# A change to a kernel

A Trainium2 kernel in raw Bass for eight cores. Each change is traced through the code before it is run; then its result is given, and at the end why.

## The inputs

From the reference program:

~~~python
kernel_name = 'mk_adaln_d1_jaxref_r8_7ec6e3'
~~~

The reference program's inputs, by name, type and shape, before any split over the cores:

~~~text
L0_attn_hidden_states: float32 [4, 1024, 256]
L0_attn_W_qkv: float32 [256, 8192]
L0_attn_W_z: float32 [256, 4096]
L0_attn_W_b: float32 [256, 32]
L0_attn_W_a: float32 [256, 32]
L0_attn_conv_w: float32 [8192, 4]
L0_attn_conv_b: float32 [8192]
L0_attn_dt_bias: float32 [32]
L0_attn_A_log: float32 [32]
L0_attn_norm_gamma: float32 [128]
L0_attn_W_out: float32 [4096, 256]
L0_ffn_w_gate_up: float32 [2048, 256]
L0_ffn_w_down: float32 [256, 1024]
L0_c: float32 [4, 256]
L0_wmod: float32 [256, 1536]
~~~

## The kernel

This version passes the check below. Parts that the changes do not touch are left out, as marked.

~~~python
from contextlib import ExitStack
from typing import NamedTuple
import numpy as np
import concourse.bass as bass
from concourse import mybir
F32 = mybir.dt.float32
BF16 = mybir.dt.bfloat16
ALU = mybir.AluOpType
ACT = mybir.ActivationFunctionType
CORES = 8
P = 128
BATCH, SEQ, D = 4, 1024, 256
KH, VH = 16, 32
C = 128
NC = 4
TOK = C * NC
HALVES = SEQ // TOK
NCC = HALVES * NC
KD = D // P
KEY_DIM = KH * P
CONV_K = 4
TAIL = CONV_K - 1
INTER = 1024
NI = INTER // P
NU = 2 * NC
BL = 32
NBL = C // BL
SB = 16
NSB = C // SB
SOLVE_OPS = 2 * (SB - 1)
# ... lines 31 to 36 stand in the diff
VEC = (0, 1, 3, 4)
ITEMS = HALVES * KH
POOL_SETUP = 16
WC = KD * 2 * P + 2 * D
class Item(NamedTuple):
    n: int
    @property
    def full(self):
        return self.n % HALVES == 1
    @property
    def f(self):
        return self.n // HALVES
    @property
    def k(self):
        return self.n // HALVES
    @property
    def p(self):
        return self.n % 2
    @property
    def w(self):
        return self.f % 2
    @property
    def r(self):
        return self.n % RING
    @property
    def l(self):
        return self.n % 3
    @property
    def m(self):
        return self.n // 2
    @property
    def half(self):
        return self.n % HALVES
    @property
    def first(self):
        return 0 if self.full else 1
    def before(self, of_prefix, of_full):
        return of_prefix * (self.n - self.f) + of_full * self.f
    def part(self, i):
        return self.before(3, 4) + i - self.first + 1
    def tap(self, i, j):
        return self.before(9, 12) + 3 * (i - self.first) + j
def adaln_block(nc, x, has_prefix, w_qkv, w_ba_in, w_c, conv_in, dt_bias, a_log, gamma, w_gu, w_down, cond, w_mod, out):
    ctx = ExitStack()
    def sb(name, shape, dt=F32):
        return ctx.enter_context(nc.sbuf_tensor(name, shape, dt))
    def sem(name):
        return ctx.enter_context(nc.semaphore(name))
    def need(eng, sem, value):
        if value > 0:
            eng.wait_ge(sem, value)
    with ctx:
        mask_incl = sb("mask_incl", [P, P])
        mask_after = sb("mask_after", [P, P])
        ident = sb("ident", [P, P])
# ... lines 92 to 97 left out
        conv_par = sb("conv_par", [P, KH, 4, 5])
        w_ba = sb("w_ba", [P, KD, 2 * VH])
        dt_b = sb("dt_b", [P, VH])
        neg_exp_a = sb("neg_exp_a", [P, VH])
# ... lines 102 to 107 left out
        ht = [sb(f"ht{t}", [P, KD, TOK]) for t in range(HALVES)]
        stats = sb("stats", [P, NCC + NC, 6])
        mean_var = sb("mean_var", [P, NCC + NC, 2])
        rstd = sb("rstd", [P, NCC + NC])
        table = sb("table", [P, 5, NCC, VH])
        states = sb("states", [P, KH, 2 * P])
        tails = sb("tails", [P, KH, 4, TAIL])
# ... lines 115 to 118 left out
        qt = [sb(f"qt{r}", [P, TOK]) for r in range(RING)]
        kt = [sb(f"kt{r}", [P, TOK]) for r in range(RING)]
        ktok = [sb(f"ktok{r}", [P, NC, P]) for r in range(RING)]
        pt = [sb(f"pt{r}", [P, NU, C]) for r in range(RING)]
        vs_all = sb("vs", [P, RING, NU, P])
        vs = [vs_all[:, r, :, :] for r in range(RING)]
        sca = [sb(f"sca{r}", [P, 8 * NC]) for r in range(RING)]
        lt = [sb(f"lt{l}", [P, NU, C]) for l in range(3)]
# ... lines 127 to 133 stand in the diff
        vt = sb("vt", [P, 2, TOK])
        ff_th = vt
        dec = sb("dec", [P, NU, C])
        kkm = sb("kkm", [P, NC, C])
        kqm = sb("kqm", [P, NC, C])
        ss = sb("ss", [P, 2 * NC])
        sums = sb("sums", [P, 2 * NC])
        rs = sb("rs", [P, 2 * NC])
        rk2 = sb("rk2", [P, 3 * NC])
        solve_tmp = sb("solve_tmp", [NU * NSB, SB * SB // 4 + SB])
        l_diag = sb("l_diag", [P, NU, C])
        t16t_diag = sb("t16t_diag", [P, NU, C])
# ... lines 146 to 157 left out
        sg = sb("sg", [P, NC, 2 * P])
        ob = sb("ob", [P, 2, 2 * P])
        ssq = sb("ssq", [P, 2, 2])
        rr = sb("rr", [P, 2, 2])
        gt = sb("gt", [P, 2, P])
        got = sb("got", [P, 2, P])
        def flat(t):
            return t[:, :, :].rearrange("p a b -> p (a b)")
# ... lines 166 to 172 stand in the diff
        wgu_t = flat(cv_th).rearrange("p (k o) -> p k o", k=KD)
        wd_t = flat(raw)[:, 0:NI * D].rearrange("p (i d) -> p i d", i=NI)
        cond_rows = tmpq
        gate_sign = flat(lt[2])[:, 0:2 * D].rearrange("p (g d) -> p g d", g=2)
        au, th_b = (flat(lt[2])[:, 512 + i * NCC * VH:512 + (i + 1) * NCC * VH].rearrange("p (c h) -> p c h", c=NCC)
                    for i in range(2))
        a_abs, a_exp = (flat(kqm)[:, i * NCC * VH:(i + 1) * NCC * VH].rearrange("p (c h) -> p c h", c=NCC) for i in range(2))
# ... lines 180 to 185 stand in the diff
        X, Q, V, J = R = [ctx.enter_context(nc.psum_tensor(name, [P, 512], F32)) for name in ("x_", "q_", "v_", "j_")]
        names = """pool_setup in_small in_cond in_wmod in_x0 in_x1 in_x1_again in_ffn in_conv scratch_zero bank_zero
# ... lines 188 to 196 stand in the diff
        t16_ready q0_done q0_ready t32_done t32_ready
        mdiag t64_diag q1_done q1_ready m12_done t21_done m12_ready t21_ready q2_done q2_ready m2_done minv_ready
        s_masked ks_done qs_done r_ready tq_ready w_done ue_ready u_ready su_done pu_done s_upd o_ready
# ... lines 200 to 205 stand in the diff
            for t in range(ITEMS + 5):
                slot(*(item(t - stage) for stage in range(6)))
        def full(item):
            return item is not None and item.full
        def unit(h, c):
            return h * NC + c
        def scalar_of(a, which, c, h):
            return table[:, which, a.half * NC + c, 2 * a.k + h:2 * a.k + h + 1]
        block = ctx.enter_context(nc.Block())
        @block.sync
        def _(sp):
# ... lines 217 to 224 left out
            sp.dma_start(dt_b[:, :], dt_bias.rearrange("(a h) -> a h", a=1).to_broadcast([P, VH])).then_inc(S["in_small"], 16)
            sp.dma_start(neg_exp_a[:, :], a_log.rearrange("(a h) -> a h", a=1).to_broadcast([P, VH])).then_inc(S["in_small"], 16)
            def load_wa(a):
                need(sp, S["proj_done"], (a.n - 1) * 4)
                sp.dma_start(wa[a.p][:, :, :], w_qkv[a.k]).then_inc(wa_in[a.p], 16)
            load_wa(Item(0))
            sp.dma_start(conv_par[:, :, :, :], conv_in).then_inc(S["in_conv"], 16)
            sp.wait_ge(S["pool_setup"], POOL_SETUP)
            sp.dma_start(t_scr, minv[0][0:NU * NBL, :, :].rearrange("p u i -> p (u i)")).then_inc(S["scratch_zero"], 16)
            sp.wait_ge(S["scratch_zero"], 16)
            def diagonal(b):
# ... lines 236 to 241 stand in the diff
                need(sp, S["lb_in"], n * 32)
                for b in range(NBL):
                    sp.dma_start(l_scr.rearrange("(u b) (j i) -> b j u i", b=NBL, i=BL)[b],
                                 lt[s.l][diagonal(b), :, diagonal(b)]).then_inc(S["lb_out"], 16)
                sp.wait_ge(S["lb_out"], (n + 1) * 16 * NBL)
                need(sp, S["solve_step"], (n - 1) * SOLVE_OPS)
                for half in range(2):
                    ps, hs = half_blocks(half)
                    sp.dma_start(blocks[s.p][ps, :].rearrange("u (j i) -> u j i", i=SB),
                                 l_scr.rearrange("u (j i) -> u j i", i=BL)[:, hs, hs]).then_inc(S["lb_in"], 16)
            def blocks_apart(v):
                need(sp, S["q0_done"], v.n)
                for b in range(NBL):
                    sp.dma_start(l_diag[diagonal(b), :, diagonal(b)], lt[v.l][diagonal(b), :, diagonal(b)]
                                 ).then_inc(S["ld_in"], 16)
            def solved_back(v):
# ... lines 258 to 261 left out
                for half in range(2):
                    ps, hs = half_blocks(half)
# ... lines 264 to 270 left out
                    sp.dma_start(t16t_diag[diagonal(b), :, diagonal(b)],
                                 t_scr.rearrange("(u b) (c i) -> b c u i", b=NBL, i=BL)[b]).then_inc(S["t16d_in"], 16)
            def load_wc(d):
                need(sp, S["y_done"], (d.f - 1) * NC)
                sp.dma_start(wc[d.w][:, :], w_c[d.k]).then_inc(wc_in[d.w], 16)
            def slot(a, s, v, d, c, o):
                if v is not None:
# ... lines 278 to 283 stand in the diff
                    load_wc(s)
                if a is not None:
                    blocks_out(a)
            slots(slot)
            sp.wait_ge(S["silu_done"], 7 * KH)
            sp.dma_start(wgu_t, w_gu).then_inc(S["in_ffn"], 16)
            sp.dma_start(wd_t, w_down).then_inc(S["in_ffn"], 16)
            sp.wait_ge(S["pu_done"], (KH - 1) * NC)
# ... lines 292 to 294 left out
        def _(pool):
# ... lines 296 to 302 left out
            setup(pool.memset(ident[:, :], 0.0))
            setup(pool.memset(ones[:, :], 1.0), True)
            setup(pool.affine_select(out=ident[:, :], in_=ident[:, :], compare_op=ALU.not_equal, fill=1.0,
                                     base=0, pattern=[[-1, P]], channel_multiplier=1))
            for m in (mask_incl, mask_after):
                setup(pool.memset(m[:, :], 1.0))
            setup(pool.memset(eye_blocks[:, :], 0.0), True)
            setup(pool.affine_select(out=mask_incl[:, :], in_=mask_incl[:, :], compare_op=ALU.is_ge, fill=0.0,
                                     base=0, pattern=[[1, P]], channel_multiplier=-1))
            setup(pool.affine_select(out=mask_after[:, :], in_=mask_after[:, :], compare_op=ALU.is_gt, fill=0.0,
# ... lines 313 to 327 left out
            for t in range(HALVES):
                deviations(t, t * NC, (t + 1) * NC)
            pool.wait_ge(S["thb_ready"], 1)
            pool.tensor_scalar(table[:, BETA, :, :], th_b[:, :, :], 0.5, 0.5, ALU.mult, ALU.add).then_inc(S["beta_ready"], 1)
            pool.wait_ge(S["beta_ready"], 1)
            pool.wait_ge(S["g_ready"], 1)
            pool.wait_ge(S["exp_ready"], 2)
            pool.wait_ge(S["in_small"], 16 * 5)
            def head(a):
                pool.wait_ge(S["conv_tap"], a.before(9, 12))
                if a.full:
                    pool.wait_ge(S["tail_saved"], a.k + 1)
# ... lines 340 to 352 stand in the diff
                                   ALU.mult, ALU.mult).then_inc(S["tail_saved"], 1)
            def key_scalars(s):
                n, r = s.n, s.r
                base = n * 8
                pool.wait_ge(S["ssk_ready"], n * NC + NC)
                need(pool, S["ue_ready"], (n - 3) * NU)
                if s.full:
# ... lines 360 to 373 left out
                cs = slice(s.half * NC, (s.half + 1) * NC)
                for h in range(2):
                    pool.tensor_tensor(sca[r][:, NAA + h * NC:NAA + (h + 1) * NC], rk2[:, 2 * NC:3 * NC],
                                       table[:, BETA, cs, 2 * s.k + h], ALU.mult).then_inc(S["sc_ready"], 1)
                pool.wait_ge(S["sc_ready"], n * 2 + 2)
                for h in range(2):
                    pool.tensor_tensor(sca[r][:, NAR + h * NC:NAR + (h + 1) * NC], sca[r][:, NAA + h * NC:NAA + (h + 1) * NC],
                                       table[:, EXP_REST, cs, 2 * s.k + h], ALU.mult).then_inc(S["scal_k"], 1)
            def query_scalars(s):
# ... lines 383 to 393 left out
                cs = slice(s.half * NC, (s.half + 1) * NC)
                for h in range(2):
                    pool.tensor_tensor(sca[r][:, EGQ + h * NC:EGQ + (h + 1) * NC], sca[r][:, RQ:RQ + NC],
                                       table[:, EXP_G, cs, 2 * s.k + h], ALU.mult).then_inc(S["scq_ready"], 1)
# ... lines 398 to 425 left out
                                       ).then_inc(S["gt_ready"], 1)
            def slot(a, s, v, d, c, o):
                if full(o):
                    step(o, 3)
                if a is not None:
                    head(a)
                if full(c):
# ... lines 433 to 439 stand in the diff
                    mask_state(c)
                if a is not None and not a.full:
                    save_tail(a)
                if full(c):
                    step(c, 1)
                if a is not None:
                    key_scalars(a)
# ... lines 447 to 453 left out
            deviations(HALVES, NCC, NCC + NC)
        @block.scalar
        def _(act):
# ... lines 457 to 459 left out
            act.activation(neg_exp_a[:, :], neg_exp_a[:, :], ACT.Exp).then_inc(S["a_decay"], 1)
            def modulate(t, dst, banks, v):
                act.wait_ge(S["mod_ready"], 3)
                for k in range(KD):
                    act.wait_ge(S["ht_psum"], t * KD + k + 1)
                    act.activation(dst[:, k, :], banks[k][:, :], ACT.Identity, bias=mod_t[:, v, k:k + 1],
                                   scale=mod_t[:, v + 1, k:k + 1]).then_inc(S["ht_ready"], 1)
            for t in range(HALVES):
                modulate(t, ht[t], R[2 * t:2 * t + 2], 0)
            ba = PB[0][:, :].rearrange("p (c h) -> p c h", c=NCC)
            act.wait_ge(S["ba_done"], 1)
            act.wait_ge(S["au_ready"], 1)
            act.activation(th_b[:, :, :], ba[:, :, 0:VH], ACT.Tanh, scale=0.5).then_inc(S["thb_ready"], 1)
            act.activation(a_abs, au[:, :, :], ACT.Abs).then_inc(S["abs_ready"], 1)
            act.wait_ge(S["abs_ready"], 1)
            act.activation(a_exp, a_abs, ACT.Exp, scale=-1.0).then_inc(S["aexp_ready"], 1)
# ... lines 476 to 478 left out
            act.wait_ge(S["cum_done"], 1)
            act.activation(table[:, EXP_G:EXP_ALL, :, :].rearrange("p e c h -> p (e c h)"), PB[1][:, :], ACT.Exp
                           ).then_inc(S["exp_ready"], 1)
            act.activation(table[:, EXP_ALL, :, :].rearrange("p c h -> p (c h)"), R[2][:, 0:NCC * VH], ACT.Exp
                           ).then_inc(S["exp_ready"], 1)
            act.wait_ge(S["in_conv"], 16)
            def evacuate(a, i):
                act.wait_ge(S["proj_done"], a.n * 4 + i + 1)
                if a.n > 0:
                    front = Item(a.n - 1)
                    act.wait_ge(S["silu_done"], front.part(max(i, front.first)))
                    if i == 0:
                        act.wait_ge(S["tail_saved"], a.n - a.f)
                if i < a.first:
                    act.activation(raw[:, i, TOK:TOK + TAIL], PB[i % 2][:, 0:TAIL], ACT.Copy).then_inc(S["raw_in"], 1)
                    return
# ... lines 495 to 506 stand in the diff
                act.wait_ge(S["conv_tap"], a.tap(i, 3))
                act.activation(th[:, i, :], cv[:, i, :], ACT.Tanh, scale=0.5).then_inc(S["th_ready"], 1)
            def k_rows(s):
                n = s.n
                act.wait_ge(S["kt_done"], n + 1)
                need(act, S["su_done"], (n - 3) * NC)
                act.activation(ktok[s.r][:, :, :], PB[1][:, :].rearrange("p (c i) -> p c i", c=NC), ACT.Copy
# ... lines 514 to 520 left out
            def k_products(s):
                act.wait_ge(S["kk_done"], s.n + 1)
                need(act, S["lt_ready"], s.n * NU)
                act.activation(kkm[:, :, :], PB[0][:, :].rearrange("p (c i) -> p c i", c=NC), ACT.Copy
                               ).then_inc(S["kkm_ready"], 1)
            def q_sums(s):
                act.wait_ge(S["qt_done"], s.f + 1)
                need(act, S["scal_q"], s.f * 3)
                for c in range(NC):
                    act.activation(squares[:, :, :], PB[0][:, c * P:(c + 1) * P].rearrange("p (a b) -> p a b", a=NC), ACT.Square,
                                   accum_out=sums[:, c:c + 1]).then_inc(S["ssq_ready"], 1)
                    act.wait_ge(S["ssq_ready"], s.f * NC + c + 1)
            def v_rows(s, h):
# ... lines 534 to 537 left out
                for c in range(NC):
                    act.activation(vs[r][:, unit(h, c), :], PB[h][:, c * P:(c + 1) * P], ACT.Copy,
                                   scale=sca[r][:, NK + c:NK + c + 1]).then_inc(S["vs_ready"], 1)
            def blocks_of(bank, rows=slice(0, P)):
                return bank[rows, 0:NU * BL].rearrange("p (u i) -> p u i", u=NU)
            def joined32(d):
                act.wait_ge(S["t32_done"], d.n + 1)
                need(act, S["q1_done"], d.n)
                act.activation(t32[:, :, :], blocks_of(J), ACT.Copy).then_inc(S["t32_ready"], 1)
# ... lines 547 to 552 left out
            def coupling32(d):
                act.wait_ge(S["q1_done"], d.n + 1)
                need(act, S["t21_done"], d.n)
                act.activation(q1s[:, :, :], blocks_of(J), ACT.Copy).then_inc(S["q1_ready"], 1)
            def joined64(d):
                act.wait_ge(S["m12_done"], d.n + 1)
                for b in range(2):
                    lo, mid = 64 * b, 64 * b + BL
                    act.activation(minv[d.p][lo:mid, :, mid:mid + BL], blocks_of(J, slice(lo, mid)), ACT.Copy
                                   ).then_inc(S["m12_ready"], 1)
            def lower64(d):
                act.wait_ge(S["t21_done"], d.n + 1)
                act.activation(t64[BL:64, :, 0:BL], blocks_of(J, slice(BL, 64)), ACT.Copy).then_inc(S["t21_ready"], 1)
            def couplings64(d):
                act.wait_ge(S["q2_done"], d.n + 1)
                act.activation(q2s[64:P, :, :], J[64:P, :].rearrange("p (u i) -> p u i", u=NU), ACT.Copy
                               ).then_inc(S["q2_ready"], 1)
            def joined128(d):
                act.wait_ge(S["m2_done"], d.n + 1)
                act.activation(minv[d.p][0:64, :, 64:P], J[0:64, :].rearrange("p (u i) -> p u i", u=NU), ACT.Copy
# ... lines 573 to 586 left out
            def new_values(c, j):
# ... lines 588 to 591 left out
                for h in range(2):
                    e = NAR + h * NC + j
                    act.activation(us_end[:, h, :], X[:, (2 + h) * P:(3 + h) * P], ACT.Copy, scale=sca[c.r][:, e:e + 1]
                                   ).then_inc(S["ue_ready"], 1)
                if c.full:
                    need(act, S["pu_done"], c.f * NC + j)
                    for h in range(2):
                        e = NAA + h * NC + j
                        act.activation(us[:, h, :], X[:, (2 + h) * P:(3 + h) * P], ACT.Copy, scale=sca[c.r][:, e:e + 1]
# ... lines 601 to 613 left out
            def slot(a, s, v, d, c, o):
# ... lines 615 to 633 left out
                    lower64(d)
                if c is not None:
                    new_values(c, 3)
                if full(c):
                    decayed_q(c, 3)
                if a is not None:
                    tanh(a, 1)
                if d is not None:
# ... lines 642 to 653 stand in the diff
                    flush(o, 3)
                if full(c):
                    flush(c, 0)
                    square_sums(c, 2)
                if a is not None:
                    k_products(a)
                if d is not None:
                    new_values(d, 0)
# ... lines 662 to 688 left out
            modulate(HALVES, ht[1], R[0:2], 2)
            for i in range(NI):
                bank = PB[0] if i % 2 == 0 else R[2]
# ... lines 692 to 697 left out
        def _(dve):
            def layernorm(src, dst, t):
# ... lines 700 to 706 left out
                for c in range(NC):
                    e = t * NC + c
                    dve.tensor_scalar(dst[:, c, :], src[:, c, :], mean_var[:, e, 0:1], rstd[:, e:e + 1], ALU.subtract, ALU.mult
# ... lines 710 to 721 left out
            for t, (name, src) in enumerate((("in_x0", xp), ("in_x1", xt))):
                dve.wait_ge(S[name], 16)
                layernorm(src, hn[t], t)
# ... lines 725 to 732 left out
            ba = PB[0][:, :].rearrange("p (c h) -> p c h", c=NCC)
            dve.wait_ge(S["ba_done"], 1)
            dve.tensor_tensor(au[:, :, :], ba[:, :, VH:2 * VH], dt_b[:, :].unsqueeze(1).to_broadcast([P, NCC, VH]), ALU.add
                              ).then_inc(S["au_ready"], 1)
            dve.wait_ge(S["aln_ready"], 1)
            dve.wait_ge(S["au_ready"], 1)
            dve.scalar_tensor_tensor(out=au[:, :, :], in0=au[:, :, :], scalar=0.0, in1=a_ln,
                                     op0=ALU.max, op1=ALU.add).then_inc(S["g_mul"], 1)
            dve.wait_ge(S["g_mul"], 1)
# ... lines 742 to 747 stand in the diff
            dve.wait_ge(S["gate_step"], 1)
            dve.tensor_scalar(gate_sign[:, :, :], gate_sign[:, :, :], -1.0, None, ALU.add).then_inc(S["gate_step"], 1)
            dve.wait_ge(S["gate_step"], 2)
            dve.tensor_tensor(gate_b[:, :, :], rows, gate_sign[:, :, :], ALU.mult).then_inc(S["gate_step"], 1)
            dve.wait_ge(S["gate_step"], 3)
            dve.scalar_tensor_tensor(out=gate_b[:, :, :], in0=gate_b[:, :, :], scalar=GATE_MIN, in1=gate_sign[:, :, :],
                                     op0=ALU.max, op1=ALU.mult).then_inc(S["gate_step"], 1)
            dve.tensor_reduce(out=ident_bl[:, :], in_=ident[:, :].rearrange("p (b c) -> p c b", c=BL), op=ALU.add,
                              axis=mybir.AxisListType.X).then_inc(S["eye_ready"], 1)
            dve.wait_ge(S["eye_ready"], 1)
            dve.tensor_copy(q0s[:, :, :], ident_bl[:, :].unsqueeze(1).to_broadcast([P, NU, BL])).then_inc(S["eye_ready"], 1)
            dve.tensor_reduce(out=second_half[:, :], in_=ident_bl[:, SB:BL], op=ALU.add, axis=mybir.AxisListType.X
# ... lines 760 to 763 left out
            def taps(a, lo, hi):
                for step in range(max(lo, 3 * a.first), hi):
                    i, j = step // TAIL, step % TAIL + 1
                    if j == 1:
                        dve.wait_ge(S["raw_in"], a.n * 4 + i + 1)
                        dve.wait_ge(S["conv_start"], a.part(i))
                        dve.wait_ge(S["head_ready"], a.n + 1)
                    else:
                        dve.wait_ge(S["conv_tap"], a.tap(i, j - 1))
                    dve.scalar_tensor_tensor(out=cv[:, i, :], in0=raw[:, i, TAIL - j:TAIL - j + TOK],
                                             scalar=conv_par[:, a.k, i, j:j + 1], in1=cv[:, i, :], op0=ALU.mult, op1=ALU.add
                                             ).then_inc(S["conv_tap"], 1)
            def silu(s, i):
# ... lines 777 to 786 left out
                dve.wait_ge(S["th_ready"], s.part(i))
                dve.scalar_tensor_tensor(out=dst, in0=th[:, i, :], scalar=1.0, in1=cv[:, i, :],
                                         op0=ALU.add, op1=ALU.mult).then_inc(S["silu_done"], 1)
            def mask_kq(s):
                dve.wait_ge(S["kq_done"], s.f + 1)
                dve.tensor_tensor(kqm[:, :, :], PB[1][:, :].rearrange("p (c i) -> p c i", c=NC),
                                  mask_incl[:, :].unsqueeze(1).to_broadcast([P, NC, C]), ALU.mult).then_inc(S["kqm_ready"], 1)
            def systems(s, h):
# ... lines 795 to 801 stand in the diff
                    u, e = unit(h, c), NAA + h * NC + c
                    dve.scalar_tensor_tensor(out=lt[s.l][:, u, :], in0=kkm[:, c, :], scalar=sca[s.r][:, e:e + 1],
                                             in1=dec[:, u, :], op0=ALU.mult, op1=ALU.mult).then_inc(S["lt_ready"], 1)
            def products(s, h):
                dve.wait_ge(S["kqm_ready"], s.f + 1)
                need(dve, S["pu_done"], (s.f - 1) * NC)
                us_ = slice(h * NC, (h + 1) * NC)
                dve.tensor_tensor(pt[s.r][:, us_, :], kqm[:, :, :], dec[:, us_, :], ALU.mult).then_inc(S["pt_ready"], 1)
            def solve(v, lo, hi):
# ... lines 811 to 817 left out
                for e in range(lo, hi):
                    j = e // 2
                    rows, cols = SB - 1 - j, j + 1
                    need(dve, S["solve_step"], base + e)
                    prod = solve_tmp[:, 0:rows * cols].rearrange("p (c i) -> p c i", i=rows)
                    if e % 2 == 0:
                        coef = block[:, j * SB + j + 1:(j + 1) * SB].unsqueeze(1).to_broadcast([NU * NSB, cols, rows])
                        row = inv[:, 0:cols, j:j + 1].to_broadcast([NU * NSB, cols, rows])
                        dve.tensor_tensor(prod, coef, row, ALU.mult).then_inc(S["solve_step"], 1)
                    else:
                        rest = inv[:, 0:cols, j + 1:SB]
# ... lines 829 to 834 left out
            def couplings16(d):
                dve.wait_ge(S["q0_done"], d.n + 1)
                dve.scalar_tensor_tensor(out=q0s[:, :, 0:SB], in0=J[:, 0:NU * SB].rearrange("p (u i) -> p u i", u=NU),
                                         scalar=second_half[:, 0:1],
                                         in1=ident_bl[:, 0:SB].unsqueeze(1).to_broadcast([P, NU, SB]), op0=ALU.mult, op1=ALU.add
                                         ).then_inc(S["q0_ready"], 1)
            def turned32(d):
                dve.wait_ge(S["t32_ready"], d.n + 1)
                need(dve, S["w_done"], (d.n - 1) * NC)
                for b in range(NBL):
                    blk = slice(b * BL, (b + 1) * BL)
                    dve.transpose(minv[d.p][blk, :, blk], J[blk, 0:NU * BL].rearrange("p (u i) -> p u i", u=NU)
                                  ).then_inc(S["mdiag"], 1)
            def right_side(c, j, h):
# ... lines 849 to 852 left out
                dve.scalar_tensor_tensor(out=rn[:, h, :], in0=X[:, h * P:(h + 1) * P],
                                         scalar=scalar_of(c, EXP_G, j, h), in1=vs[c.r][:, unit(h, j), :],
                                         op0=ALU.mult, op1=ALU.subtract).then_inc(S["r_ready"], 1)
            def state(c, j):
                dve.wait_ge(S["su_done"], c.n * NC + j + 1)
                for h in range(2):
                    st = states[:, c.k, h * P:(h + 1) * P]
                    dve.scalar_tensor_tensor(out=st, in0=st, scalar=scalar_of(c, EXP_ALL, j, h),
                                             in1=X[:, h * P:(h + 1) * P], op0=ALU.mult, op1=ALU.add
# ... lines 862 to 985 left out
            def gated_add(dst, src, banks, gate, half_sem, done_sem):
                for i in range(2):
                    dve.tensor_tensor(y_tmp[:, 2 * i:2 * i + 2, :], banks[i][:, :].rearrange("p (c d) -> p c d", c=2),
                                      gate_b[:, gate, :].unsqueeze(1).to_broadcast([P, 2, D]), ALU.mult).then_inc(half_sem, 1)
# ... lines 990 to 992 left out
            dve.wait_ge(S["y_done"], KH * NC)
# ... lines 994 to 997 left out
            layernorm(x1, hn[0], HALVES)
            for i in range(NI):
                gate, up = (PB[0], PB[1]) if i % 2 == 0 else (R[2], R[3])
# ... lines 1001 to 1011 left out
        def _(pe):
            mm = pe.matmul
            def to_channels(t, src, banks):
                pe.wait_ge(S["hn_ready"], t * NC + NC)
                for k in range(KD):
                    for c in range(NC):
                        last = pe.transpose(banks[k][:, c * P:(c + 1) * P], src[:, c, k * P:(k + 1) * P], ident[:, :])
                    last.then_inc(S["ht_psum"], 1)
# ... lines 1020 to 1022 left out
            for i, v in enumerate(VEC):
                for hh in range(KD):
                    o = i * KD + hh
                    for k in range(KD):
                        last = mm(Y[0][:, o:o + 1], w_mods[:, k, v * D + hh * P:v * D + (hh + 1) * P], cond_silu[:, k:k + 1],
                                  start=(k == 0), stop=(k == KD - 1))
            last.then_inc(S["mod_done"], 1)
            to_channels(0, hn[0], R[0:2])
            pe.wait_ge(S["rows_ready"], KD)
            for i, v in enumerate((2, 5)):
                for k in range(KD):
                    last = mm(Y[1][:, i * D:(i + 1) * D], cond_rows[:, k, :], w_mods[:, k, v * D:(v + 1) * D],
                              start=(k == 0), stop=(k == KD - 1))
            last.then_inc(S["gates_done"], 1)
            to_channels(1, hn[1], R[2:4])
            pe.wait_ge(S["in_small"], 16 * 5)
            for t in range(HALVES):
                pe.wait_ge(S["ht_ready"], (t + 1) * KD)
                for c in range(NC):
                    o = (t * NC + c) * 2 * VH
                    for k in range(KD):
                        last = mm(PB[0][:, o:o + 2 * VH], ht[t][:, k, c * C:(c + 1) * C], w_ba[:, k, :],
                                  start=(k == 0), stop=(k == KD - 1))
            last.then_inc(S["ba_done"], 1)
            pe.wait_ge(S["g_ready"], 1)
            g_all = table[:, G_, :, :].rearrange("p c h -> p (c h)")
            for i, (m, o) in enumerate(((mask_incl, PB[1][:, 0:NCC * VH]), (mask_after, PB[1][:, NCC * VH:2 * NCC * VH]),
# ... lines 1050 to 1055 stand in the diff
            for y in Y:
                for g in range(2):
                    last = mm(y[:, g * D:(g + 1) * D], zeros[:, 0:P], zeros, start=True, stop=True, skip_group_check=True)
# ... lines 1059 to 1064 stand in the diff
                    if i == 0:
                        pe.wait_ge(wa_in[a.p], (a.m + 1) * 16)
                    if i < 2:
                        need(pe, S["vs_ready"], a.n * NU)
                    elif i - 2 < a.first:
                        pe.wait_ge(S["raw_in"], a.n * 4 + i - 1)
                    else:
                        pe.wait_ge(S["conv_start"], a.part(i - 2))
                last = mm(PB[i % 2][:, 0:tokens.stop - tokens.start], wa[a.p][:, k, i * P:(i + 1) * P], ht[a.half][:, k, tokens],
# ... lines 1074 to 1087 stand in the diff
                last.then_inc(S["kt_done"], 1)
# ... lines 1089 to 1095 stand in the diff
                    pe.wait_ge(S["silu_done"], s.part(1))
                for c in range(NC):
                    cs = slice(c * C, (c + 1) * C)
                    last = mm(PB[i][:, cs], kt[s.r][:, cs], rhs[:, cs], start=True, stop=True)
                last.then_inc(done, 1)
            def q_rows(s):
                pe.wait_ge(S["kkm_ready"], s.n + 1)
                pe.wait_ge(S["silu_done"], s.part(1))
                for c in range(NC):
                    last = pe.transpose(PB[0][:, c * P:(c + 1) * P], qt[s.r][:, c * C:(c + 1) * C], ident[:, :])
                last.then_inc(S["qt_done"], 1)
            def v_rows(s, h):
# ... lines 1108 to 1117 left out
                pe.wait_ge(S["silu_done"], s.part(2 + h))
                for c in range(NC):
                    last = pe.transpose(PB[h][:, c * P:(c + 1) * P], vt[:, h, c * C:(c + 1) * C], ident[:, :])
                last.then_inc(S["v_tr"], 1)
            def z_rows(c, i):
# ... lines 1123 to 1129 left out
                for j in (2 * i, 2 * i + 1):
                    for k in range(KD):
                        last = mm(V[:, j % 2 * 2 * P:(j % 2 + 1) * 2 * P], ht[1][:, k, j * C:(j + 1) * C], wz[c.w][:, k, :],
                                  start=(k == 0), stop=(k == KD - 1))
                last.then_inc(S["z_done"], 1)
            def to_value_channels(c, j):
# ... lines 1136 to 1140 left out
                for h in range(2):
                    last = pe.transpose(V[:, h * P:(h + 1) * P], gt[:, h, :], ident[:, :])
                last.then_inc(S["gtr_done"], 1)
            def project_out(c, j):
                pe.wait_ge(S["got_ready"], c.f * NC + j + 1)
                for h in range(2):
                    last = mm(Y[j // 2][:, j % 2 * D:(j % 2 + 1) * D], got[:, h, :], wo[c.w][:, h, :], start=False, stop=False,
                              skip_group_check=True)
                last.then_inc(S["y_done"], 1)
            def join16(d):
# ... lines 1151 to 1154 left out
                for u in range(NU):
                    last = mm(J[:, u * SB:(u + 1) * SB], l_diag[:, u, :], t16[:, u, 0:SB], start=True, stop=True)
                last.then_inc(S["q0_done"], 1)
            def make32(d):
# ... lines 1159 to 1161 left out
                for u in range(NU):
                    last = mm(J[:, u * BL:(u + 1) * BL], t16t_diag[:, u, :], q0s[:, u, :], start=True, stop=True)
                last.then_inc(S["t32_done"], 1)
            def join32(d):
                n = d.n
                pe.wait_ge(S["mdiag"], n * NBL + NBL)
                for u in range(NU):
                    for b in range(2):
                        lo, mid, hi = 64 * b, 64 * b + BL, 64 * b + 64
                        last = mm(J[mid:hi, u * BL:(u + 1) * BL], lt[d.l][lo:mid, u, mid:hi], t32[lo:mid, u, :],
                                  start=True, stop=True)
                last.then_inc(S["q1_done"], 1)
            def make64(d):
                n, minv_d = d.n, minv[d.p]
                pe.wait_ge(S["q1_ready"], n + 1)
                for u in range(NU):
                    for b in range(2):
                        lo, mid, hi = 64 * b, 64 * b + BL, 64 * b + 64
                        last = mm(J[lo:mid, u * BL:(u + 1) * BL], q1s[mid:hi, u, :], minv_d[mid:hi, u, mid:hi],
                                  start=True, stop=True)
                last.then_inc(S["m12_done"], 1)
                for u in range(NU):
                    last = mm(J[BL:64, u * BL:(u + 1) * BL], minv_d[BL:64, u, BL:64], q1s[BL:64, u, :], start=True, stop=True)
                last.then_inc(S["t21_done"], 1)
            def join64(d):
# ... lines 1187 to 1190 left out
                for u in range(NU):
                    last = mm(J[64:P, u * 64:(u + 1) * 64], lt[d.l][0:64, u, 64:P], t64[:, u, :], start=True, stop=True)
                last.then_inc(S["q2_done"], 1)
            def make128(d):
                n = d.n
                pe.wait_ge(S["q2_ready"], n + 1)
                for u in range(NU):
                    last = mm(J[0:64, u * 64:(u + 1) * 64], q2s[64:P, u, :], minv[d.p][64:P, u, 64:P], start=True, stop=True)
                last.then_inc(S["m2_done"], 1)
            def states_in(c, j):
                n = c.n
                cs = slice(j * C, (j + 1) * C)
# ... lines 1203 to 1207 left out
                mm(X[:, 0:2 * P], kt[c.r][:, cs], states[:, c.k, :], start=True, stop=True).then_inc(S["ks_done"], 1)
                if c.full:
                    need(pe, S["o_ready"], c.f * NC + j)
                    mm(Q[:, 0:2 * P], qt[c.r][:, cs], states[:, c.k, :], start=True, stop=True).then_inc(S["qs_done"], 1)
            def w_rows(c, j):
                n = c.n
                pe.wait_ge(S["r_ready"], n * NU + 2 * j + 2)
                for h in range(2):
                    last = mm(X[:, (2 + h) * P:(3 + h) * P], minv[c.p][:, unit(h, j), :], rn[:, h, :], start=True, stop=True)
                last.then_inc(S["w_done"], 1)
            def chunk_out(c, j):
# ... lines 1219 to 1222 left out
                mm(X[:, 0:2 * P], ktok[c.r][:, j, :], us_end[:, :, :].rearrange("p h i -> p (h i)"), start=True, stop=True
                   ).then_inc(S["su_done"], 1)
                if c.full:
                    pe.wait_ge(S["pt_ready"], c.f * 2 + 2)
                    pe.wait_ge(S["tq_ready"], c.f * NU + 2 * j + 2)
                    for h in range(2):
                        last = mm(Q[:, (2 + h) * P:(3 + h) * P], pt[c.r][:, unit(h, j), :], us[:, h, :], start=True, stop=True)
# ... lines 1230 to 1234 left out
            def slot(a, s, v, d, c, o):
# ... lines 1236 to 1252 left out
                    make64(d)
                if full(o):
                    to_value_channels(o, 3)
                if c is not None:
                    w_rows(c, 3)
                if a is not None:
                    parts(a, 3)
                if d is not None:
# ... lines 1261 to 1274 stand in the diff
                    states_in(d, 0)
                if a is not None:
                    gram(a, 0)
                    k_rows(a)
                if d is not None:
                    w_rows(d, 0)
                if full(c):
# ... lines 1282 to 1315 left out
            to_channels(HALVES, hn[0], R[0:2])
            pe.wait_ge(S["ht_ready"], (HALVES + 1) * KD)
            pe.wait_ge(S["in_ffn"], 32)
            for i in range(NI):
                pair = (PB[0], PB[1]) if i % 2 == 0 else (R[2], R[3])
                need(pe, S["ff_ready"], i - 1)
                for bank, o, done in ((pair[0], i, S["gate_done"]), (pair[1], NI + i, S["up_done"])):
                    for k in range(KD):
                        last = mm(bank[:, :], wgu_t[:, k, o * P:(o + 1) * P], ht[1][:, k, :], start=(k == 0), stop=(k == KD - 1))
                    last.then_inc(done, 1)
            pe.wait_ge(S["ff_ready"], NI)
            for c in range(NC):
                for i in range(NI):
                    last = mm(R[c // 2][:, c % 2 * D:(c % 2 + 1) * D], ff[:, i, c * C:(c + 1) * C], wd_t[:, i, :],
# ... lines 1330 to 1332 left out
def build_program():
    nc = bass.Bass("TRN2", target_bir_lowering=False)
    def given(name, shape):
        return nc.dram_tensor(name, shape, F32, kind="ExternalInput").ap()
    adaln_block(
        nc,
        x=given("x", [HALVES, P, NC, D]),
        has_prefix=given("has_prefix", [P, 1]),
        w_qkv=given("w_qkv", [KH, P, KD, 4 * P]),
        w_ba_in=given("w_ba_in", [P, KD, 2 * VH]),
        w_c=given("w_c", [KH, P, WC]),
        conv_in=given("conv_in", [P, KH, 4, 5]),
        dt_bias=given("dt_bias", [VH]),
        a_log=given("a_log", [VH]),
# ... lines 1347 to 1351 left out
        out=nc.dram_tensor("out", [P, NC, D], F32, kind="ExternalOutput").ap(),
    )
    return nc
def by_head(parts, axis):
# ... lines 1356 to 1358 left out
    q, k = (t.reshape(*shape, KH, 1, P, *rest) for t in (q, k))
    v = v.reshape(*shape, KH, 2, P, *rest)
    return np.concatenate((q, k, v), axis=axis + 1)
def kernel(L0_attn_hidden_states, L0_attn_W_qkv, L0_attn_W_z, L0_attn_W_b, L0_attn_W_a, L0_attn_conv_w,
# ... lines 1363 to 1367 left out
    w_qkv = qkv.reshape(KD, P, KH, 4 * P).transpose(2, 1, 0, 3)
    w_z = np.asarray(L0_attn_W_z).reshape(KD, P, KH, 2 * P).transpose(2, 1, 0, 3).reshape(KH, P, KD * 2 * P)
    w_o = np.asarray(L0_attn_W_out).reshape(KH, 2, P, D).transpose(0, 2, 1, 3).reshape(KH, P, 2 * D)
# ... lines 1371 to 1373 left out
    shared = {
        "w_qkv": w_qkv,
        "w_ba_in": w_ba.reshape(KD, P, 2 * VH).transpose(1, 0, 2),
# ... lines 1377 to 1387 left out
    for core in range(CORES):
        b, half = divmod(core, HALVES)
        halves = x[b].reshape(HALVES, NC, P, D).transpose(0, 2, 1, 3)
        prefix = halves[0] if half else np.zeros_like(halves[0])
        in_maps.append({
            **shared,
            "x": np.ascontiguousarray(np.stack((prefix, halves[half]))),
            "has_prefix": np.full((P, 1), half, np.float32),
# ... lines 1396 to 1399 left out
    for core in range(CORES):
        b, half = divmod(core, HALVES)
        out[b, half * TOK:(half + 1) * TOK] = res.results[core]["out"].transpose(1, 0, 2).reshape(TOK, D)
    return out
~~~

## The check

Each version is built for the chip and then run in the instruction-level simulator with its race detector on. The run must end, and the outputs must be finite and agree with the reference within bounds. A version can fail by a data race, a semaphore race, a deadlock, NaN or inf, wrong values, a read of memory that it has not written, or a refusal by the build. The simulator fills memory that was never written with NaN and refuses most reads of bytes that still belong to an earlier tile.

## Change 1, to the kernel above

~~~diff
--- before.py
+++ after.py
@@ -31,6 +31,7 @@
 EPS_NORM = 1e-6
 EPS_LN = 1e-5
 GATE_MIN = 0.25
+LOG_MIN = -1e30
 BETA, G_, EXP_G, EXP_REST, EXP_ALL = range(5)
 RQ, NK, NAA, EGQ, NAR = 0, NC, 2 * NC, 4 * NC, 6 * NC
 RING = 4
@@ -127,7 +128,8 @@
         blocks = [sb(f"blocks{p}", [NU * NSB, SB * SB]) for p in range(2)]
         tinv = [sb(f"tinv{p}", [NU * NSB, SB * SB]) for p in range(2)]
         minv = [sb(f"minv{p}", [P, NU, C]) for p in range(2)]
-        gm = sb("gm", [P, NU, C])
+        gm = [sb(f"gm{p}", [P, NU, C]) for p in range(2)]
+        g_rows = sb("g_rows", [P, HALVES, C])
         raw = sb("raw", [P, 4, TAIL + TOK])
         cv_th = sb("cv_th", [P, 8, TOK])
         cv, th = cv_th[:, 0:4, :], cv_th[:, 4:8, :]
@@ -166,7 +168,7 @@
         xp, xt = (flat(b).rearrange("p (c d) -> p c d", c=NC) for b in pt[0:2])
         ff_g = flat(pt[2]).rearrange("p (a t) -> p a t", a=2)
         w_mods = vs_all[:, 0:3, :, :].rearrange("p r u i -> p (r u i)").rearrange("p (k n) -> p k n", k=KD)
-        hn = [flat(b).rearrange("p (c d) -> p c d", c=NC) for b in (gm, lt[1])]
+        hn = [flat(b).rearrange("p (c d) -> p c d", c=NC) for b in (gm[0], lt[1])]
         x1 = flat(dec).rearrange("p (c d) -> p c d", c=NC)
         y_tmp = flat(pt[3]).rearrange("p (c d) -> p c d", c=NC)
         ff = vs_all[:, :, :, :].rearrange("p r u i -> p (r u i)").rearrange("p (i t) -> p i t", i=NI)
@@ -180,6 +182,7 @@
         a_ln = flat(kkm)[:, 0:NCC * VH].rearrange("p (c h) -> p c h", c=NCC)
         zeros = flat(us_end)
         l_scr = nc.dram_tensor("l_scratch", [NU * NBL, BL * BL], F32, kind="Internal").ap()
+        g_scr = nc.dram_tensor("g_scratch", [HALVES * KH, NU * C], F32, kind="Internal").ap()
         t_scr = nc.dram_tensor("t_scratch", [NU * NBL, BL * BL], F32, kind="Internal").ap()
         Y = [ctx.enter_context(nc.psum_tensor(f"y{i}", [P, 512], F32)) for i in range(2)]
         PB = [ctx.enter_context(nc.psum_tensor(f"pb{i}", [P, 512], F32)) for i in range(2)]
@@ -188,9 +191,10 @@
         cond_tanh a_decay neg_a silu_half cond_ready rows_ready mod_done gates_done mod_ready gate_step eye_ready y_zero
         ln_stats ln_eps ln_rstd hn_ready ht_psum ht_ready ba_done au_ready thb_ready abs_ready aexp_ready
         aln_ready g_ready g_mul cum_done exp_ready beta_ready
+        cum_rows rows_copied cum_cols cum_ready rows_out rows0 rows1 gm_sub
         x1_half x1_ready gate_done up_done th_ff ff_half ff_ready down_done down_half out_ready out_stored
         wa0 wa1 wc0 wc1
-        head_ready gm_ready proj_done raw_in conv_start conv_tap tail_saved d_done d_ready
+        head_ready gm_ready proj_done raw_in conv_start conv_tap tail_saved d_ready
         th_ready silu_done kk_done kq_done kkm_ready kqm_ready qt_done ssq_ready ssk_ready
         scal_k scal_q sc_ready scq_ready kt_done ktok_ready v_tr vs_ready lt_ready pt_ready
         lb_out lb_in ld_in tb_init solve_step tb_out t16_in t16d_in
@@ -200,6 +204,7 @@
         z_done z_ready sg_ready og_ready sq_acc rr_eps rr_ready gt_ready gtr_done got_ready y_done"""
         S = {n: sem(n) for n in names.split()}
         wa_in, wc_in = [S["wa0"], S["wa1"]], [S["wc0"], S["wc1"]]
+        rows_in = [S["rows0"], S["rows1"]]
         def slots(slot):
             def item(n):
                 return Item(n) if 0 <= n < ITEMS else None
@@ -236,6 +241,19 @@
                 return slice(b * BL, (b + 1) * BL)
             def half_blocks(half):
                 return slice(half * NU * NBL, (half + 1) * NU * NBL), slice(half * SB, (half + 1) * SB)
+            for t in range(HALVES):
+                sp.wait_ge(S["rows_copied"], 1)
+                for c in range(NC):
+                    sp.dma_start(g_scr[t * KH:(t + 1) * KH, :].rearrange("k (h c i) -> c (k h) i", h=2, c=NC)[c],
+                                 g_rows[c * VH:(c + 1) * VH, t, :]).then_inc(S["rows_out"], 16)
+            sp.wait_ge(S["rows_out"], HALVES * NC * 16)
+            sp.wait_ge(S["ht_psum"], HALVES * KD)
+            def load_rows(a):
+                need(sp, S["d_ready"], a.n - 1)
+                row = a.half * KH + a.k
+                sp.dma_start(gm[a.p][:, :, :].rearrange("p u i -> p (u i)"),
+                             g_scr[row:row + 1, :].to_broadcast([P, NU * C])).then_inc(rows_in[a.p], 16)
+            load_rows(Item(0))
             def blocks_out(s):
                 n = s.n
                 sp.wait_ge(S["lt_ready"], n * NU + NU)
@@ -278,6 +296,7 @@
                     solved_back(v)
                 if a is not None and a.n + 1 < ITEMS:
                     load_wa(Item(a.n + 1))
+                    load_rows(Item(a.n + 1))
                 if s is not None:
                     blocks_apart(s)
                 if full(s):
@@ -340,13 +359,16 @@
                     pool.tensor_copy(raw[:, :, 0:TAIL], tails[:, a.k, :, :]).then_inc(S["head_ready"], 1)
                 else:
                     pool.memset(raw[:, :, 0:TAIL], 0.0).then_inc(S["head_ready"], 1)
-            def masked_g(a):
-                need(pool, S["ht_psum"], 2 * KD)
-                need(pool, S["d_done"], a.n * 2)
-                for h in range(2):
-                    for c in range(NC):
-                        pool.tensor_scalar(gm[:, unit(h, c), :], mask_incl[:, :], scalar_of(a, G_, c, h), 1.0,
-                                           ALU.mult, ALU.mult).then_inc(S["gm_ready"], 1)
+            def log_decays(a):
+                rows = gm[a.p][:, :, :].rearrange("p (h c) i -> p h c i", h=2)
+                cols = table[:, G_, a.half * NC:(a.half + 1) * NC, 2 * a.k:2 * a.k + 2].rearrange("p c h -> p h c")
+                pool.wait_ge(rows_in[a.p], a.m * 16 + 16)
+                pool.wait_ge(S["cum_ready"], 1)
+                pool.tensor_tensor(rows, rows, cols.unsqueeze(3).to_broadcast([P, 2, NC, C]), ALU.subtract
+                                   ).then_inc(S["gm_sub"], 1)
+                pool.wait_ge(S["gm_sub"], a.n + 1)
+                pool.tensor_scalar(gm[a.p][:, :, :], gm[a.p][:, :, :], 0.0, LOG_MIN, ALU.min, ALU.max
+                                   ).then_inc(S["gm_ready"], 1)
             def save_tail(a):
                 pool.wait_ge(S["raw_in"], a.n * 4 + 4)
                 pool.tensor_scalar(tails[:, a.k, :, :], raw[:, :, TOK:TOK + TAIL], prefix_flag[:, 0:1], 1.0,
@@ -433,7 +455,7 @@
                     step(c, 0)
                     gates(c, 1)
                 if a is not None:
-                    masked_g(a)
+                    log_decays(a)
                 if s is not None:
                     start_solver(s)
                 if c is not None and not c.full:
@@ -495,12 +517,11 @@
                 act.activation(raw[:, i, TAIL:TAIL + TOK], PB[i % 2][:, :], ACT.Copy).then_inc(S["raw_in"], 1)
                 act.activation(cv[:, i, :], PB[i % 2][:, :], ACT.Identity, bias=conv_par[:, a.k, i, 4:5],
                                scale=conv_par[:, a.k, i, 0:1]).then_inc(S["conv_start"], 1)
-            def decay(a, h):
-                act.wait_ge(S["d_done"], a.n * 2 + h + 1)
+            def decay(a):
+                act.wait_ge(S["gm_ready"], a.n + 1)
                 need(act, S["lt_ready"], a.n * NU)
                 need(act, S["pt_ready"], a.f * 2)
-                act.activation(dec[:, h * NC:(h + 1) * NC, :], PB[h][:, :].rearrange("p (c i) -> p c i", c=NC), ACT.Exp
-                               ).then_inc(S["d_ready"], 1)
+                act.activation(dec[:, :, :], gm[a.p][:, :, :], ACT.Exp).then_inc(S["d_ready"], 1)
             def tanh(a, i):
                 if i < a.first:
                     return
@@ -642,12 +663,11 @@
                     couplings64(d)
                 if a is not None:
                     evacuate(a, 3)
-                    decay(a, 0)
                 if d is not None:
                     joined128(d)
                 if a is not None:
                     tanh(a, 2)
-                    decay(a, 1)
+                    decay(a)
                 if full(d):
                     decayed_q(d, 0)
                 if full(o):
@@ -742,6 +762,11 @@
             dve.wait_ge(S["neg_a"], 1)
             dve.tensor_tensor(table[:, G_, :, :], au[:, :, :], neg_exp_a[:, :].unsqueeze(1).to_broadcast([P, NCC, VH]),
                               ALU.mult).then_inc(S["g_ready"], 1)
+            dve.wait_ge(S["cum_rows"], 1)
+            dve.tensor_copy(g_rows[:, :, :].rearrange("p t i -> p (t i)"), X[:, 0:HALVES * C]).then_inc(S["rows_copied"], 1)
+            dve.wait_ge(S["cum_done"], 1)
+            dve.wait_ge(S["cum_cols"], 1)
+            dve.tensor_copy(table[:, G_, :, :].rearrange("p c h -> p (c h)"), J[:, 0:NCC * VH]).then_inc(S["cum_ready"], 1)
             dve.wait_ge(S["gates_done"], 1)
             rows = Y[1][:, :].rearrange("p (g d) -> p g d", g=2)
             dve.tensor_scalar(gate_sign[:, :, :], rows, 0.0, 2.0, ALU.is_ge, ALU.mult).then_inc(S["gate_step"], 1)
@@ -795,7 +820,7 @@
                 n = s.n
                 if h == 0:
                     need(dve, S["q2_done"], n - 2)
-                    dve.wait_ge(S["d_ready"], n * 2 + 2)
+                    dve.wait_ge(S["d_ready"], n + 1)
                     dve.wait_ge(S["sc_ready"], n * 2 + 2)
                     dve.wait_ge(S["kkm_ready"], n + 1)
                 for c in range(NC):
@@ -1050,6 +1075,14 @@
                                         (ones, R[2][:, 0:NCC * VH]))):
                 last = mm(o, m[:, :], g_all, start=True, stop=True)
             last.then_inc(S["cum_done"], 1)
+            for t in range(HALVES):
+                last = mm(X[:, t * C:(t + 1) * C], table[:, G_, t * NC:(t + 1) * NC, :].rearrange("p c h -> p (c h)"),
+                          mask_incl[:, :], start=True, stop=True)
+            last.then_inc(S["cum_rows"], 1)
+            pe.wait_ge(S["rows_copied"], 1)
+            for t in range(HALVES):
+                last = pe.transpose(J[:, t * P:(t + 1) * P], g_rows[:, t, :], ident[:, :])
+            last.then_inc(S["cum_cols"], 1)
             pe.wait_ge(S["gate_step"], 3)
             pe.wait_ge(S["mod_ready"], 1)
             pe.wait_ge(S["bank_zero"], 1)
@@ -1059,6 +1092,7 @@
             last.then_inc(S["y_zero"], 1)
             pe.wait_ge(S["thb_ready"], 1)
             pe.wait_ge(S["exp_ready"], 2)
+            pe.wait_ge(S["cum_ready"], 1)
             def project(a, i, k):
                 tokens = slice(0, TOK) if i >= a.first else slice(TOK - TAIL, TOK)
                 if k == 0:
@@ -1074,14 +1108,9 @@
                           start=(k == 0), stop=(k == KD - 1))
                 if k == KD - 1:
                     last.then_inc(S["proj_done"], 1)
-            def decay(a, h):
-                pe.wait_ge(S["gm_ready"], a.n * NU + NU)
-                pe.wait_ge(S["conv_start"], a.part(2 + h))
-                mm(PB[h][:, :], mask_after[:, :], gm[:, h * NC:(h + 1) * NC, :].rearrange("p c i -> p (c i)"),
-                   start=True, stop=True).then_inc(S["d_done"], 1)
             def k_rows(s):
                 n = s.n
-                pe.wait_ge(S["d_ready"], n * 2 + 2)
+                pe.wait_ge(S["conv_start"], s.part(3))
                 pe.wait_ge(S["silu_done"], s.part(1) if not s.full else s.part(0))
                 for c in range(NC):
                     last = pe.transpose(PB[1][:, c * P:(c + 1) * P], kt[s.r][:, c * C:(c + 1) * C], ident[:, :])
@@ -1089,7 +1118,7 @@
             def gram(s, i):
                 rhs, done = ((kt[s.r], S["kk_done"]), (qt[s.r], S["kq_done"]))[i]
                 if i == 0:
-                    pe.wait_ge(S["d_ready"], s.n * 2 + 1)
+                    pe.wait_ge(S["conv_start"], s.part(2))
                     pe.wait_ge(S["silu_done"], s.part(1) if not s.full else s.part(0))
                 else:
                     pe.wait_ge(S["ktok_ready"], s.n + 1)
@@ -1261,14 +1290,10 @@
                     join64(d)
                 if c is not None:
                     chunk_out(c, 3)
-                if a is not None:
-                    decay(a, 0)
                 if d is not None:
                     make128(d)
                 if full(o):
                     project_out(o, 2)
-                if a is not None:
-                    decay(a, 1)
                 if full(c):
                     to_value_channels(c, 0)
                 if d is not None:
~~~

### Trace

1. The diff, hunk by hunk.
 - `LOG_MIN` is a new constant.
 - `gm` becomes two buffers, and `g_rows` [128, 2, 128] is new. That adds 4096 + 1024 bytes per partition.
 - `hn[0]` now aliases `gm[0]`.
 - `g_scr` is a new DRAM scratch [32, 1024].
 - Semaphores: `cum_rows rows_copied cum_cols cum_ready rows_out rows0 rows1 gm_sub` are added and `d_done` goes.
 - SP stores `g_rows` to `g_scr`, and `load_rows` broadcasts a row into `gm[a.p]`, once before the slots and once per slot.
 - Pool: `masked_g` becomes `log_decays`.
 - ACT: two `decay` halves from PB become one read of `gm`.
 - DVE copies X to `g_rows` and J to `table[G_]`, and `systems` waits `d_ready` n+1.
 - PE gains set-up matmuls and transposes and loses `decay`. `k_rows` and `gram` wait `conv_start`.

2. Is the arithmetic the same? `mask_incl` keeps ones where i - p >= 0. The new matmul therefore gives X[(c h), i] = sum over j <= i of g, with 4*32 = 128 output partitions. The old product summed g over rows common to `mask_after` and `mask_incl`. With `mask_after` meaning l > j (its pattern line is left out), that is cum_i - cum_j for i >= j and 0 otherwise. The new rows-minus-columns difference is the same for i >= j. For i < j it is nonnegative, because g is a negative decay, and `ALU.min` with 0.0 brings it to 0, so Exp gives 1 in both versions. Rows and columns come from the same `g_rows` values, so the diagonal is exactly 0. Subtracting sums loses some fp32 digits. A sum near 1000 costs about 1e-4 in the exponent, which is small. The clamp at -1e30 still gives Exp = 0.

3. Do the indices agree? The transpose puts (c h) of half t at J columns t*128 + c*32 + h, which is the flat (c h) of `table[:, G_]` with c running over 8. The store view `"k (h c i) -> c (k h) i"` has strides k 1024 and h 512, so (k h) merges with step 512. Each `[c]` is [32, 128], as is `g_rows[c*32:(c+1)*32, t, :]`, and partition 2k+h matches the table's head order. `load_rows` takes row `half*KH + k`, whose layout (h c i) is `gm`'s unit h*4+c. Shapes and meaning close.

4. Set-up PSUM. X is R[0] and J is R[3], earlier read by ACT's `modulate`. Before the new matmuls PE has passed `ht_ready` 2 and 4, so those reads are done. DVE reads X after `cum_rows`. PE meanwhile waits `rows_copied`, then writes J, another bank. DVE reads J after `cum_cols`, and PE waits `cum_ready` before the items. ACT's exponentials read PB[1] and R[2], also other banks. DVE overwrites `table[G_]` after `cum_done` and `cum_cols`, and the second follows the row matmuls in PE order (matmuls complete in program order by the Trainium skill's TensorE page). No G_ reader is left unordered in the printed lines.

5. Can set-up deadlock? DVE reaches the X copy after `g_ready`. PE has waited `g_ready` and issues the row matmuls without needing DVE's gate steps. DVE's `gates_done` was issued by PE earlier, and PE's `gate_step` 3 wait comes after the `cum_cols` transposes. SP waits `rows_copied` after its small loads and `load_wa(Item(0))`. The lines for the x loads are left out, but nothing printed after SP's new block feeds the gate computation. No cycle is seen.

6. DRAM ordering and the first load. Eight stores each add 16, and SP waits 2*4*16 = 128, the full total, before the first read. The load's read of what these separate stores write is ordered by such a wait, and it is there. `gm[0]` as `hn[0]` was read by PE's `to_channels(0)`. SP waits `ht_psum` 4, so the overwrite is ordered. `gm[1]` has no earlier user in the printed lines.

7. Ring of two, by hand.
 - n=0 loads `gm[0]` with target rows0 >= 16.
 - In slot 0 SP loads n=1 with no wait, and rows1 reaches 16.
 - In slot 1 it loads n=2 into `gm[0]` after `d_ready` >= 1, so Exp of item 0 has read it. Pool's target is m*16+16 = 32.
 - n=17: `d_ready` >= 16 covers item 15, the previous user of `gm[1]`; target 8*16+16 = 144.
 - n=31: `d_ready` >= 30 covers item 29; target 256.
 Only one load per semaphore is in flight, so no wait can be filled by a later load. `gm_sub` n+1 orders Pool's two passes, including across Q7 cores.

8. Does the SP wait stall a slot? In slot t it needs `d_ready` >= t. SP's `blocks_out` in slot t-1 already waited `lt_ready` t*8, and `systems` had to see `d_ready` t for that. The new wait is thus met already. ACT's `decay(a)` needs Pool's `gm_ready`, as the old one did through PE, and stands no earlier than before.

9. What went with PE's `decay`? `k_rows` writes PB[1] after the part 3 evacuation: `conv_start` part(3) is 3 for item 0, 7 for item 1 and 112 for item 31. `gram` writes PB[0] after part(2). Those are the last readers of each bank, and ACT is strict FIFO, so the raw copy is earlier too. `dec` is guarded by `lt_ready` n*8 and `pt_ready` f*2. `systems` waits `d_ready` n+1, one increment per item, and `products` follows it on DVE. The waits inside `v_rows` are partly left out, but their banks' readers did not involve `d_done`.

10. Operands. Pool's `tensor_tensor` has patterns h, c, i behind the partition: three free dims, which the three-pattern tensor form holds, all in SBUF. The immediates are fp32. `g_scr` is DRAM and broadcast over 128 partitions as `dt_bias` is. At the end `hn[0]` is rewritten after `y_done`. DVE has by then seen `d_ready` 31, so the last read of `gm[0]`, item 30's, is over.

11. Does 5120 bytes fit? Bytes per partition of the printed allocations:
 - masks, `conv_par`, `w_ba`, `dt_b`, `neg_exp_a`: 3584; `ht` and statistics: 8624; table, states, tails: 22272
 - `qt`, `kt`, `ktok`: 24576; `pt`, `vs`, `sca`: 33280; `lt`: 12288
 - blocks, `tinv`, `minv`: 12288; `raw`, `cv_th`, `vt`: 28720; `dec`, `kkm`, `kqm`: 8192
 - small sums and `solve_tmp`: 464; the two diagonals: 8192; `sg` to `got`: 8224
 Together 170704; with both `gm` and `g_rows`, 179920. The left-out lines hold `wa`, `wc` (16384 if two each), the small solver blocks, `us`, `rn`, `gate_b` and more, plausibly 30 to 33 KB. That comes close to the about 208 KiB of usable bytes, and their exact shapes are not printed. The sum cannot be closed; it is a residual risk, not a finding.

12. The forecast is a pass. The riskiest new access is SP's broadcast into `gm[a.p]` while ACT may still read it, closed by `need(sp, S["d_ready"], a.n - 1)`. Behind it stands only the tight SBUF total, which would be a build refusal.

Verdict before the run: it passes the check (chance of passing: 76 in 100).

### Result

The version passed the check. It also gave the right result on a Trainium2 chip.

## Why change 1 passed

A near version failed with a semaphore race:

~~~text
SemaphoreRace: Pool (I-1160) waits for semaphore $145 rows_in >= 16, which can be met by SP (I-72) (incremented it to 16) and also by SP (I-74) (incremented it to 32): on hardware the wait may pass after either.
~~~

From that version to this one:

~~~diff
--- before.py
+++ after.py
@@ -192,5 +192,5 @@
         ln_stats ln_eps ln_rstd hn_ready ht_psum ht_ready ba_done au_ready thb_ready abs_ready aexp_ready
         aln_ready g_ready g_mul cum_done exp_ready beta_ready
-        cum_rows rows_copied cum_cols cum_ready rows_out rows_in gm_sub
+        cum_rows rows_copied cum_cols cum_ready rows_out rows0 rows1 gm_sub
         x1_half x1_ready gate_done up_done th_ff ff_half ff_ready down_done down_half out_ready out_stored
         wa0 wa1 wc0 wc1
@@ -205,4 +205,5 @@
         S = {n: sem(n) for n in names.split()}
         wa_in, wc_in = [S["wa0"], S["wa1"]], [S["wc0"], S["wc1"]]
+        rows_in = [S["rows0"], S["rows1"]]
         def slots(slot):
             def item(n):
@@ -252,5 +253,5 @@
                 row = a.half * KH + a.k
                 sp.dma_start(gm[a.p][:, :, :].rearrange("p u i -> p (u i)"),
-                             g_scr[row:row + 1, :].to_broadcast([P, NU * C])).then_inc(S["rows_in"], 16)
+                             g_scr[row:row + 1, :].to_broadcast([P, NU * C])).then_inc(rows_in[a.p], 16)
             load_rows(Item(0))
             def blocks_out(s):
@@ -362,5 +363,5 @@
                 rows = gm[a.p][:, :, :].rearrange("p (h c) i -> p h c i", h=2)
                 cols = table[:, G_, a.half * NC:(a.half + 1) * NC, 2 * a.k:2 * a.k + 2].rearrange("p c h -> p h c")
-                pool.wait_ge(S["rows_in"], a.n * 16 + 16)
+                pool.wait_ge(rows_in[a.p], a.m * 16 + 16)
                 pool.wait_ge(S["cum_ready"], 1)
                 pool.tensor_tensor(rows, rows, cols.unsqueeze(3).to_broadcast([P, 2, NC, C]), ALU.subtract
~~~

The version holds because each half of `gm` has its own load semaphore. `load_rows(Item(0))` is issued before the slots. Item 1 is loaded in slot 0 with `need(sp, S["d_ready"], a.n - 1)` equal to 0, so nothing waits and both loads can be in flight.

With one `rows_in`, Pool's wait for 16 could be met by either increment. The message says exactly that: SP I-72 took it to 16 and SP I-74 to 32. These are likely the loads of items 0 and 1; the message does not name the items. The DMA page of the Trainium skill gives the same rule: two DMAs in flight that share a semaphore can fill each other's count, so each in-flight slot needs its own.

`rows_in[a.p]` with target `a.m * 16 + 16` separates them. The next load on the same semaphore, item 2, waits `d_ready` >= 1. That Exp follows `gm_ready`, which follows Pool's wait on `rows0` >= 16. So at most one load per semaphore is outstanding, and the same wait stops SP overwriting `gm[a.p]` before ACT has read it.

The trace in hindsight. The forecast was right. Step 7 decided it: items 0 and 1 load together, on rows0 and rows1, and "Only one load per semaphore is in flight". Its numbers recount: targets 32 (item 2), 144 (item 17) and 256 (item 31), behind `d_ready` 1, 16 and 30.

Step 11's printed total recounts to 179920, but "plausibly 30 to 33 KB" for the left-out buffers was a guess; the build settles that the kernel fits. Step 2 assumed the sense of `mask_after` and step 5 the x loads, both left out; step 9 rested on partly unseen `v_rows` lines. The pass in the simulator and the right result on the chip answer those doubts for this version. Step 12 named the overwrite as riskiest; the near run broke on the count.

To carry over. When a change prefetches by DMA into alternating buffers, check whether two loads can be in flight on one semaphore. If so, give each buffer its own, and trace that its next load is ordered after the consumer's wait on the previous count, or after the increments which that wait counts.
